# A change to a kernel

A Trainium2 kernel in Tile. Each change is traced through the code before it is run; then its result is given, and at the end why.

## The inputs

From the reference program:

~~~python
kernel_name = 'mk_gps_d4_gnn_r8_c858e6'
~~~

The reference program's inputs, by name, type and shape:

~~~text
x: float32 [1250, 512]
src: int32 [21250]
dst: int32 [21250]
edge_attr_2: float32 [21250, 2]
edge_weight: float32 [21250]
L0_gnn_Wl: float32 [3, 512, 512]
L0_gnn_bl: float32 [3, 512]
L0_gnn_Wr: float32 [3, 512, 512]
L0_gnn_br: float32 [3, 512]
L0_gnn_We: float32 [3, 2, 512]
L0_gnn_att: float32 [3, 512]
L0_gnn_b_out: float32 [3, 512]
L0_gnn_gamma: float32 [3, 512]
L0_gnn_beta: float32 [3, 512]
L0_mix_W_qkv: float32 [512, 1536]
L0_mix_W_out: float32 [512, 512]
L0_mix_b_out: float32 [512]
L0_ffn_gate_w: float32 [1, 512, 8]
L0_ffn_experts: float32 [8, 512, 512]
L1_gnn_W1: float32 [512, 1024]
L1_gnn_att_src1: float32 [4, 256]
L1_gnn_att_dst1: float32 [4, 256]
L1_gnn_b1: float32 [1024]
L1_gnn_W2: float32 [1024, 1024]
L1_gnn_att_src2: float32 [4, 256]
L1_gnn_att_dst2: float32 [4, 256]
L1_gnn_b2: float32 [1024]
L1_gnn_fcW: float32 [1024, 512]
L1_gnn_fcb: float32 [512]
L1_mix_Wq: float32 [512, 512]
L1_mix_Wk: float32 [512, 512]
L1_mix_Wv: float32 [512, 512]
L1_mix_W1: float32 [512, 512]
L1_mix_W2: float32 [512, 512]
L1_ffn_gate_w: float32 [8, 512]
L1_ffn_gate_b: float32 [8]
L1_ffn_sw1: float32 [2, 256, 512]
L1_ffn_sb1: float32 [2, 256]
L1_ffn_sw2: float32 [2, 512, 256]
L1_ffn_sb2: float32 [2, 512]
L1_ffn_rw1: float32 [8, 256, 512]
L1_ffn_rb1: float32 [8, 256]
L1_ffn_rw2: float32 [8, 512, 256]
L1_ffn_rb2: float32 [8, 512]
L2_gnn_W_bases: float32 [512, 256]
L2_gnn_W_comb: float32 [512, 32]
L2_gnn_b_comb: float32 [32]
L2_gnn_conv_bias: float32 [512]
L2_gnn_W_res: float32 [512, 512]
L2_gnn_b_res: float32 [512]
L2_gnn_gamma: float32 [512]
L2_gnn_beta: float32 [512]
L2_mix_W_qkv: float32 [1536, 512]
L2_mix_W_out: float32 [512, 512]
L2_mix_b_out: float32 [512]
L2_ffn_rc_w1: float32 [512, 512, 3]
L2_ffn_rc_b1: float32 [512]
L2_ffn_rc_w2: float32 [10, 512, 3]
L2_ffn_rc_b2: float32 [10]
L2_ffn_sh_w1: float32 [256, 512, 9]
L2_ffn_sh_b1: float32 [256]
L2_ffn_sh_w2: float32 [512, 256, 1]
L2_ffn_sh_b2: float32 [512]
L2_ffn_e_w1: float32 [10, 512, 256]
L2_ffn_e_b1: float32 [10, 256]
L2_ffn_e_w2: float32 [10, 256, 512]
L2_ffn_e_b2: float32 [10, 512]
L2_ffn_ln_g: float32 [512]
L2_ffn_ln_b: float32 [512]
L3_gnn_W: float32 [512, 512]
L3_gnn_b: float32 [512]
L3_mix_w_qkv: float32 [1536, 512]
L3_mix_w_out: float32 [512, 512]
L3_mix_b_out: float32 [512]
L3_ffn_Wg: float32 [512, 32]
L3_ffn_W1: float32 [32, 512, 512]
L3_ffn_b1: float32 [32, 512]
L3_ffn_W2: float32 [32, 512, 512]
L3_ffn_b2: float32 [32, 512]
~~~

## The kernel

This version passes the check below. Parts that the changes do not touch are left out, as marked.

~~~python
from collections import deque
from contextlib import ExitStack, contextmanager
from itertools import islice
import numpy as np
import concourse.bacc as bacc
import concourse.bass as bass
import concourse.tile as tile
from concourse import mybir
from concourse.bass_utils import run_bass_kernel_spmd
F32 = mybir.dt.float32
F32R = mybir.dt.float32r
BF16 = mybir.dt.bfloat16
F16 = mybir.dt.float16
I32 = mybir.dt.int32
U32 = mybir.dt.uint32
U16 = mybir.dt.uint16
U8 = mybir.dt.uint8
AF = mybir.ActivationFunctionType
ALU = mybir.AluOpType
AX = mybir.AxisListType
N = 1250
D = 512
NT = 10
NP = NT * 128
LAST = N - (NT - 1) * 128
E = 21250
E2 = E + N
EC = 176
ED = 168
RT = 29
RUN = 512
BN = 107
NB = 12
CB = 8
GE = 4
NG = 55
T = NG * GE
BR = 120
WR = (NB - 1) * BN + BR
FG = 4 * NB - 1
FT = FG * GE
BW = 4 * 27
PAIRS = ((0, 6, 0), (6, 9, 1), (9, 16, 2))
QN = 27
QK = 3
QC = 2 * QK
QP = 32
SIGNS = 20
ROOM = 15 * 128
ROOM_LAST = 11 * 128
BIG = 2.0 ** 100
SLICES = ((0, 512), (512, 512), (1024, 256))
CSL = ((0, 417), (417, 417), (834, 416))
CAP = 98
def rows(t):
    return LAST if t == NT - 1 else 128
class Net:
    def __init__(self, ctx, tc, I):
        self.tc, self.nc, self.I = tc, tc.nc, I
        nc = self.nc
        self.const = ctx.enter_context(tc.tile_pool(name="const", bufs=1))
        self.dram = ctx.enter_context(
            tc.tile_pool(name="dram", bufs=1, space=bass.MemoryType.DRAM))
        self.sm = ctx.enter_context(tc.tile_pool(name="small", bufs=2))
        self.mv = self.const.tile([128, NT, 2], F32, name="mvx")
        self.rs = self.const.tile([128, NT], F32, name="rsx")
        self.known = set()
        self._evac = 0
        c = self.const
        self.x = c.tile([128, NT, D], F32, name="x")
        self.ones = c.tile([128, 128], F32, name="ones")
        nc.vector.memset(self.ones, 1.0)
        ji = c.tile([128, 128], F32, name="iota_free")
        nc.gpsimd.iota(ji, pattern=[[1, 128]], base=0, channel_multiplier=0,
                       allow_small_or_imprecise_dtypes=True)
        self.iota = ji
        pi = c.tile([128, 1], F32, name="iota_part")
        nc.gpsimd.iota(pi, pattern=[[0, 1]], base=0, channel_multiplier=1,
                       allow_small_or_imprecise_dtypes=True)
        self.part = pi
        self.ident = c.tile([128, 128], F32, name="ident")
        nc.vector.tensor_scalar(self.ident, ji, pi, None, op0=ALU.is_equal)
        self.identb = c.tile([128, 128], BF16, name="identb")
        nc.vector.tensor_copy(self.identb, self.ident)
        self.tri = c.tile([128, 128], F32, name="tri")
# ... lines 86 to 90 left out
        self.rin = self.dram.tile([RT * 128, D], F32, name="routed_in")
        self.rout = self.dram.tile([RT * 128, D], F32, name="routed_out")
        self.dummy = c.tile([128, NT], F32, name="dummy")
        nc.vector.memset(self.dummy, 0.0)
        nc.vector.tensor_scalar(self.dummy[:, NT - 1:NT], pi, float(LAST), None, op0=ALU.is_ge)
    @contextmanager
    def psum(self, mm=4, tp=4, more=0):
        with self.tc.tile_pool(name="psum", bufs=1, space=bass.MemoryType.PSUM) as self.ps:
# ... lines 99 to 101 left out
    def weights(self, w=4, b=5):
        with self.tc.tile_pool(name="weights", bufs=w) as self.wp, \
                self.tc.tile_pool(name="biases", bufs=b) as self.bp:
# ... lines 105 to 207 left out
    def gather(self, out, table, idx):
        self.nc.gpsimd.indirect_dma_start(
            out=out, out_offset=None, in_=table,
            in_offset=bass.IndirectOffsetOnAxis(ap=idx, axis=0),
            bounds_check=table.shape[0] - 1, oob_is_err=False)
# ... lines 213 to 222 left out
    def count_edges(self):
        nc, c = self.nc, self.const
        self.given = c.tile([128, NB], F32, name="given")
        self.before = c.tile([128, NB], F32, name="before")
        with self.tc.tile_pool(name="prep0", bufs=1, side="right") as t1:
# ... lines 228 to 239 left out
            signs = t1.tile([128, ED], F32, name="signs")
            ends = t1.tile([128, 3, NB], F32, name="ends")
            for q in range(3):
                nc.vector.tensor_scalar(ends[:, q, :], self.iota[:, :NB], -float(BN),
                                        0.5 - QN * (q + 1), op0=ALU.mult, op1=ALU.add)
            ends = ends.rearrange("p q b -> p (q b)")
            for i in range(SIGNS):
                nc.scalar.activation(signs, dst, AF.Sign, bias=ends[:, i:i + 1],
                                     accum_out=cnt[:, NB + 2 + i:NB + 3 + i])
            for i in range(SIGNS, 3 * NB):
                at = float(i % NB * BN + QN * (i // NB + 1))
                nc.vector.scalar_tensor_tensor(junk, dst, at, one, op0=ALU.is_ge, op1=ALU.mult,
                                               accum_out=cnt[:, NB + 2 + i:NB + 3 + i])
            for b in range(NB + 1):
                nc.vector.scalar_tensor_tensor(junk, dst, float(b * BN), one, op0=ALU.is_ge,
# ... lines 255 to 288 left out
    def prepare_edges(self):
# ... lines 290 to 293 left out
        self.srcI = c.tile([128, ng * GE], I32, name="srcI")
# ... lines 295 to 297 left out
        with self.tc.tile_pool(name="prep", bufs=1, side="right") as t1:
            start = t1.tile([128, NB], F32, name="start")
            if self.fast:
                nc.vector.tensor_scalar(start, self.iota[:, :NB], 4.0, None, op0=ALU.mult)
# ... lines 302 to 306 left out
    def place_edges(self, t1, start):
# ... lines 308 to 316 left out
        for i, x in enumerate((self.iota[:ng, :NB], start[:ng], self.given[:ng],
# ... lines 318 to 333 left out
        nc.gpsimd.iota(idx, pattern=[[1, n5]], base=0, channel_multiplier=0,
                       allow_small_or_imprecise_dtypes=True)
# ... lines 336 to 340 left out
        nc.vector.tensor_scalar(nodes, node, -1.0, float(N), op0=ALU.mult, op1=ALU.add)
# ... lines 342 to 351 left out
    def place_loops(self, t1, idx, node, nodes, place):
# ... lines 353 to 360 left out
        nc.vector.tensor_scalar(late, i, float(QP), None, op0=ALU.is_ge)
        for q in (2, 3):
            nc.vector.scalar_tensor_tensor(late, i, float(QP * q), late, op0=ALU.is_ge,
# ... lines 364 to 374 left out
    def place_groups(self, t1, start):
# ... lines 376 to 385 left out
        nc.vector.tensor_scalar(nt[:, NB - 1:], nt[:, NB - 1:], float(N - NB * BN), None,
# ... lines 387 to 394 left out
        nc.gpsimd.iota(ti, pattern=[[1, NG]], base=0, channel_multiplier=0,
                       allow_small_or_imprecise_dtypes=True)
        pm = t1.tile([128, 1], F32, name="pm")
        nc.vector.tensor_scalar(pm, self.part, float(BN), None, op0=ALU.is_ge)
# ... lines 399 to 409 left out
        for b in range(NB):
# ... lines 411 to 416 left out
            if b:
                nc.vector.scalar_tensor_tensor(block, ti, start[:, b:b + 1], block,
                                               op0=ALU.is_ge, op1=ALU.add)
# ... lines 420 to 426 left out
    def take_edges(self, t1, edgeI, node, m1, at):
# ... lines 428 to 450 left out
        self.local = self.dram.tile([NB, 4 * n5], BF16, name="local")
# ... lines 452 to 455 left out
    def sort_edges(self, t1, start):
        nc = self.nc
        tab = self.dram.tile([128 * T, 6], F32, name="edge_table")
        with self.tc.tile_pool(name="sort", bufs=1) as p:
# ... lines 460 to 480 left out
            for b in range(1, NB + 1):
                nc.vector.tensor_scalar(ge[:, b, :], dst, float(b * BN), None, op0=ALU.is_ge)
# ... lines 483 to 495 left out
            base = p.tile([128, NB], F32, name="base")
            nc.vector.tensor_scalar(base, start, 128.0 * GE, -1.0, op0=ALU.mult, op1=ALU.add)
            nc.vector.tensor_tensor(base, base, before, op=ALU.add)
# ... lines 499 to 501 left out
            for b in range(NB):
                nc.vector.scalar_tensor_tensor(tmp, inc[:, b, :], base[:, b:b + 1], eq[:, b, :],
# ... lines 504 to 521 left out
    def onehot_steps(self):
        nc = self.nc
        self.nbt = self.dram.tile([self.ng, BW if self.fast else 128, 128 * GE],
                                  U8 if self.fast else BF16, name="nbt")
        self.oht = self.dram.tile([self.ng, 128, 128 * GE], BF16, name="oht")
        self.stab = self.dram.tile([NP, 12], F32, name="stab")
        if self.fast:
            self.hbt = self.dram.tile([NB, 128, QC * 128], BF16, name="hbt")
            self.nbl = self.dram.tile([NB, BW, 128], U8, name="nbl")
        with self.tc.tile_pool(name="oh", bufs=2) as p, \
                self.tc.tile_pool(name="oh1", bufs=1) as p1:
# ... lines 533 to 543 left out
            for g in range(self.groups):
                ohb = p.tile([128, GE, 128], BF16, tag="ohb", name="ohb")
                nc.vector.tensor_tensor(
                    ohb, self.iota.unsqueeze(1).to_broadcast([128, GE, 128]),
# ... lines 548 to 550 left out
                if self.fast:
# ... lines 552 to 561 left out
                    if last:
                        new = p.tile([128, 12], F32, tag="acc", name="acc", bufs=3)
                        nc.vector.tensor_copy(new, m4)
                        self.store_block(nc.sync, self.stab, b, new)
# ... lines 566 to 585 left out
    def mark_rows(self, p, p1):
# ... lines 587 to 590 left out
        nc.vector.tensor_scalar(off, self.part, float(QP), None, op0=ALU.is_ge)
        for q in (2, 3):
            nc.vector.scalar_tensor_tensor(off, self.part, float(QP * q), off, op0=ALU.is_ge,
# ... lines 594 to 598 left out
        nc.vector.tensor_scalar(off, off, float(QN), -1000.0, op0=ALU.is_ge, op1=ALU.mult)
        nc.vector.tensor_tensor(row, row, off, op=ALU.add)
        two = p1.tile([128, 3], F32, name="two")
        nc.vector.tensor_scalar(two[:, 2:], self.part, 2.0 * QN, -2.0 * QN, op0=ALU.is_ge,
# ... lines 603 to 614 left out
        for b in range(NB):
            src = at.pop(b)
# ... lines 617 to 639 left out
    def mean_edges(self):
        nc = self.nc
        self.eat = self.dram.tile([10, self.ng * GE * 128], F32, name="eat")
        mtab = self.dram.tile([RUN + NP + RUN, 2], F32, name="mtab")
        with self.tc.tile_pool(name="mean", bufs=1) as p1:
# ... lines 645 to 669 left out
                at = 128 * GE - n
                parts = [(QP * q, QP * q + QP, QN * q) for q in range(4)] if self.fast else \
                    ((0, n, 0),)
                for lo, hi, m in parts:
                    one = p1.tile([self.ng, n], F32, tag="mgl", name="mgl")[:, :hi - lo]
                    nc.vector.tensor_tensor(one, mg[:, m:m + hi - lo, i], self.loops[:, lo:hi],
                                            op=ALU.mult)
                    nc.vector.tensor_tensor(f[:, at + lo:at + hi], f[:, at + lo:at + hi], one,
                                            op=ALU.add)
                hi = p1.tile([self.ng, 128 * GE], F32R, name="hi%d" % i)
                nc.scalar.copy(hi, f)
                lo = p1.tile([self.ng, 128 * GE], F32R, name="lo%d" % i)
                nc.vector.tensor_tensor(lo, f, hi.bitcast(F32), op=ALU.subtract)
                for j, x in enumerate((hi, hi, lo, lo)):
                    nc.sync.dma_start(self.eat[4 * i + j].rearrange("(g e) -> g e", g=self.ng),
                                      x.bitcast(F32))
            one = p1.tile([self.ng, 128 * GE], F32, name="one")
            nc.vector.memset(one, 1.0)
            for i in (8, 9):
                nc.sync.dma_start(self.eat[i].rearrange("(g e) -> g e", g=self.ng), one)
            self.turn_fields((2, 3))
    def count_steps(self):
        nc = self.nc
        p = self.count_pool
        wide = p.tile([128, NP], F16, tag="wide", name="wide", bufs=1)
        nc.gpsimd.iota(wide, pattern=[[1, NP]], base=0, channel_multiplier=0,
                       allow_small_or_imprecise_dtypes=True)
        acc = p.tile([128, NP], F32, tag="acc", name="acc", bufs=2)
        nc.vector.memset(acc, 0.0)
        for g in range(NG):
            ohb = p.tile([128, GE, 128], BF16, tag="ohb", name="ohb", bufs=3)
            nc.sync.dma_start(ohb.rearrange("p j e -> p (j e)"), self.oht[g])
            sums = []
            for i, (s, n) in enumerate(SLICES):
                sums.append((self.tp([128, n]) if i < 2 else self.mm([128, n]), s, n))
            for j in range(GE):
                ohs = p.tile([128, NP], BF16, tag="ohs", name="ohs", bufs=2)
                nc.vector.tensor_scalar(ohs, wide, self.rec[:, g * GE + j, 0:1], None,
                                        op0=ALU.is_equal)
                for m, s, n in sums:
                    nc.tensor.matmul(m, lhsT=ohb[:, j, :], rhs=ohs[:, s:s + n],
                                     start=j == 0, stop=j == GE - 1)
            new = p.tile([128, NP], F32, tag="acc", name="acc", bufs=2)
            for m, s, n in sums:
                nc.vector.scalar_tensor_tensor(new[:, s:s + n], acc[:, s:s + n],
                                               self.same[:, g:g + 1], m,
                                               op0=ALU.mult, op1=ALU.add)
# ... lines 717 to 722 stand in the diff
        wide = p.tile([128, N + 1], F16, tag="wide", name="wide")
        nc.gpsimd.iota(wide, pattern=[[1, N + 1]], base=-1, channel_multiplier=0,
                       allow_small_or_imprecise_dtypes=True)
        at = p.tile([128, self.ng * GE], F32, tag="at", name="at")
        nc.vector.tensor_scalar(at, self.rec[:, :, 0], -1.0, 0.5, op0=ALU.mult, op1=ALU.add)
# ... lines 728 to 739 stand in the diff
                nc.vector.tensor_scalar(o, wide, self.rec[:, t, 0:1], 2.0, op0=ALU.is_ge,
                                        op1=ALU.mult)
            elif signs:
                nc.scalar.activation(o, wide, AF.Sign, bias=at[:, t:t + 1])
            else:
                nc.vector.tensor_scalar(o, wide, self.rec[:, t, 0:1], None, op0=ALU.is_equal)
            made[i] = o
        for i in range(2):
            make(i)
        for i, (b, g, j) in enumerate(tiles):
            if i + 2 < len(tiles):
                make(i + 2)
            first = i == 0 or tiles[i - 1][0] != b
            last = i + 1 == len(tiles) or tiles[i + 1][0] != b
            if first:
                sums = [(self.more([128, n]), s, n) for s, n in slices]
            o = made.pop(i)
            for m, s, n in sums:
                nc.tensor.matmul(m, lhsT=hot[g][:, j, :], rhs=o[:, s:s + n], start=first,
                                 stop=last)
            if last:
                new = p.tile([128, NP], F16, tag="acc", name="acc")
                nc.vector.memset(new[:, N:], 0.0)
                if signs:
                    half = p.tile([128, N + 1], F32, tag="half", name="half")
                    for m, s, n in sums:
                        nc.scalar.activation(half[:, s:s + n], m, AF.Copy, scale=0.5)
                    nc.vector.tensor_tensor(new[:, :N], half[:, 1:], half[:, :N],
                                            op=ALU.subtract)
                else:
                    for m, s, n in sums:
                        c = s == 0
                        nc.scalar.copy(new[:, s - 1 + c:s - 1 + n], m[:, int(c):])
                self.store_block(nc.sync, self.ctab, b, new)
            yield
    def count(self, n=1):
        for _ in range(n):
            next(self.counting, None)
    def linear_attention_steps(self, xn, xT, w_qkv, w_out, b_out, qscale, finish, added=None,
                               need=None, ws=None):
        nc = self.nc
        HT = NT // 2
        def phi(out, psum):
            r = tmp.tile([128, D], F32, tag="r", name="r")
            nc.scalar.activation(r, psum, AF.Relu, scale=-1.0)
            nc.scalar.activation(r, r, AF.Exp, scale=-1.0)
            nc.vector.scalar_tensor_tensor(out, psum, 0.0, r, op0=ALU.max, op1=ALU.add)
        with self.tc.tile_pool(name="la", bufs=1) as p, \
                self.tc.tile_pool(name="latmp", bufs=2) as tmp:
# ... lines 789 to 840 left out
            for i in range(NT + 2):
# ... lines 842 to 858 left out
                if 1 <= i <= NT:
                    qT = tmp.tile([128, 4, 128], F32, tag="qT", name="qT")
                    self.transpose_tile(qT, Q.pop(i - 1))
                    QT[i - 1] = qT
                yield
                if i >= 2:
                    t = i - 2
                    self.add_to_x(t, self.nat(QT.pop(t), kvo, 0))
# ... lines 867 to 869 left out
    def gatv2(self, cur):
        nc, I = self.nc, self.I
        W = D + 1
        with self.tc.tile_pool(name="gat", bufs=3) as p, \
                self.tc.tile_pool(name="gatw", bufs=2) as pw:
            state = {}
            def prepare(k):
                L = {}
                L["tl"] = self.dram.tile([NP, W], F32, name="xl%d" % k)
                L["tr"] = self.dram.tile([WR + 8, 2, D], F32, name="xr%d" % k)
                L["H"] = self.dram.tile([NP, W], F32, name="h%d" % k)
# ... lines 881 to 933 left out
            def edges(L):
# ... lines 935 to 940 left out
                def load(g):
                    xl = p.tile([128, GE, W], F32, tag="xl", name="xl", bufs=6)
                    for j in range(GE):
                        t = g * GE + j
                        self.gather(xl[:, j, :], L["tl"][:, :], self.srcI[:, t:t + 1])
# ... lines 946 to 974 left out
                def logits(i):
                    g, j = divmod(i, GE)
                    d = G[g]
                    s = M.pop(i)
# ... lines 979 to 1025 left out
                def combine(g):
                    d = G.pop(g)
# ... lines 1028 to 1101 left out
    def store_block(self, engine, table, b, src):
        R = min(BN, NP - b * BN)
        for lo, hi in ((0, 96), (96, R)):
            engine.dma_start(table[b * BN + lo:b * BN + hi], src[lo:hi])
    def gat_vectors(self, k, pool):
        nc, I = self.nc, self.I
        L = {"k": k, "pool": pool}
        L["tl"] = self.dram.tile([NP, D + 1], F32, name="xl%d" % k)
        L["tr"] = self.dram.tile([NP + 16, 2, D], F32, name="xr%d" % k)
        L["ends"] = self.dram.tile([10, D], F32, name="xe%d" % k)
        L["vb"] = self.dram.tile([2, D], F32, name="vb%d" % k)
# ... lines 1113 to 1115 left out
    def gat_weights(self, L, p):
# ... lines 1117 to 1139 left out
        nc.vector.tensor_scalar(sign[:4], self.part[:4], 3.0, None, op0=ALU.is_ge)
# ... lines 1141 to 1215 left out
    def gatv2_fast(self, L, xtab):
        nc, I = self.nc, self.I
        with self.tc.tile_pool(name="gat", bufs=2) as p, self.weights(2, 1):
# ... lines 1219 to 1222 left out
            for k in range(3):
                otab = self.dram.tile([NP, D], F32, name="x%d" % (k + 1))
# ... lines 1225 to 1227 left out
    def gat_layer(self, L, p, xtab, otab, big):
# ... lines 1229 to 1252 left out
        def load(g):
# ... lines 1254 to 1256 left out
            for j in range(GE - plain):
                t = g * GE + j
                self.gather(xl[:, j, :], L["tl"][:, :], self.srcI[:, t:t + 1])
# ... lines 1260 to 1331 left out
        def logits(i):
            g, j = divmod(i, GE)
            d = G[g]
            s = M.pop(i)
# ... lines 1336 to 1342 left out
        def tiles(b):
# ... lines 1344 to 1411 left out
        def mix(b, k):
            def rows_of(t):
                return G[4 * b + t // GE]["xl"][:, t % GE, :D]
            def f():
# ... lines 1416 to 1418 left out
                n = tiles(b)
# ... lines 1420 to 1435 left out
        def finish(b):
            d = B.pop(b)
# ... lines 1438 to 1443 left out
            nc.vector.scalar_tensor_tensor(h, d["y"], r, cur.pop(b),
# ... lines 1445 to 1532 left out
        late.extend((1, f) for f in L.pop("rest", ()))
# ... lines 1534 to 1598 left out
    def run(self, fast):
# ... lines 1600 to 1602 left out
        with self.tc.tile_pool(name="arm", bufs=1) as self.arm:
# ... lines 1604 to 1622 left out
    def layer0_ffn_to_layer1_attn(self):
        fast = self.fast
        count_ctx = ExitStack()
        def count_pool():
            self.count_pool = count_ctx.enter_context(
                self.tc.tile_pool(name="count", bufs=1, side="right"))
        self.ctab = self.dram.tile([NP, NP], F16 if fast else F32, name="ctab")
        with self.tc.tile_pool(name="l1a", bufs=1) as p:
            xnT = p.tile([128, 4, NP], F32, name="xnT")
            with self.tc.tile_pool(name="l1b", bufs=1) as pb:
                xn = pb.tile([128, NT, D], F32, name="xn")
                with self.weights(), self.psum(3, 2, 3) if fast else self.psum():
                    count_pool()
                    self.counting = self.count_blocks(range(CB), True) if fast else iter(())
                    ws = self.layer0_ffn(xn, xnT)
                    self.count(NB * 16)
                    count_ctx.close()
                    count_pool()
                    if fast:
                        steps = islice(self.count_blocks(range(CB, NB), False), 3, None, 4)
# ... lines 1643 to 1648 left out
            with self.psum(2, 2, 4), self.tc.tile_pool(name="l1g", bufs=1, side="right") as pg:
                self.gat_dense(xnT, pg)
    def layer0_attn(self):
        nc, I = self.nc, self.I
        with self.tc.tile_pool(name="l0", bufs=1) as p:
            xn = p.tile([128, NT, D], F32, name="xn")
            with self.tc.tile_pool(name="edge", bufs=1, side="right") as pe:
# ... lines 1656 to 1658 left out
                with self.tc.tile_pool(name="l0t", bufs=1) as pt:
                    xnT = pt.tile([128, 4, NP], F32, name="xnT")
                    self.turn_fields(range(6))
                    nc.vector.tensor_copy(self.srcI, self.rec[:, :, 0])
# ... lines 1663 to 1665 left out
                        lambda o, d: nc.vector.tensor_scalar(o, d, 1e-6, None, op0=ALU.add))
                    for _ in self.onehot_steps():
                        next(steps, None)
                    self.mean_edges()
                    for _ in steps:
                        pass
            self.gatv2(xn)
    def layer0_attn_fast(self):
        nc, I = self.nc, self.I
        xtab = self.dram.tile([NP, D], F32, name="x0")
        with self.tc.tile_pool(name="gat0", bufs=1) as pv:
            self.gat_first(pv, xtab)
    def gat_first(self, pv, xtab):
        nc, I = self.nc, self.I
        L = self.gat_vectors(0, pv)
        with self.tc.tile_pool(name="l0", bufs=1) as p, \
                self.tc.tile_pool(name="l0tab", bufs=2) as pt:
            xn = p.tile([128, NT, D], F32, name="xn")
            xnT = p.tile([128, 4, NP], F32, name="xnT")
            with self.tc.tile_pool(name="edge", bufs=1, side="right") as pe, \
                    self.weights(), self.psum(4, 3, 1):
                self.edge_pool = pe
                for _ in self.gat_weights(L, pt):
                    pass
                self.prepare_edges()
                for t in range(NT):
                    self.ready(t)
                for t in range(NT):
                    self.norm_tile(t, xn[:, t, :])
                    nc.scalar.dma_start(xtab[t * 128:(t + 1) * 128, :], xn[:, t, :])
                    self.transpose_tile(xnT[:, :, t * 128:(t + 1) * 128], xn[:, t, :])
                self.turn_fields(range(6))
                nc.vector.tensor_copy(self.srcI, self.rec[:, :, 0])
                attention = self.linear_attention_steps(
                    xn, xnT, I["L0_mix_W_qkv"], I["L0_mix_W_out"], I["L0_mix_b_out"], 1.0,
                    lambda o, d: nc.vector.tensor_scalar(o, d, 1e-6, None, op0=ALU.add))
                next(attention)
                def steps():
                    for t in range(NT):
                        for i, f in enumerate(self.gat_tables(
                                L, pt, t, lambda c: xnT[:, c, t * 128:(t + 1) * 128],
                                self.mm)):
                            f()
                            if i % 5 == 4:
                                yield
                    yield from attention
                steps = steps()
                for i, _ in enumerate(self.onehot_steps()):
# ... lines 1714 to 1719 stand in the diff
        with self.psum(4, 2, 1):
            self.gatv2_fast(L, xtab)
    def load_x(self, src):
        nc = self.nc
        nc.vector.memset(self.x[:, NT - 1, :], 0.0)
        main = (NT - 1) * 128
        nc.sync.dma_start(self.x[:, :NT - 1, :],
                          src[:main, :].rearrange("(t p) d -> p t d", p=128))
        nc.sync.dma_start(self.x[:LAST, NT - 1, :], src[main:, :])
    def layer0_ffn(self, xn, xnT):
        nc, I = self.nc, self.I
        M = N // 8
        RM = NP // 8
        buf = self.buf
        obuf = self.dram.tile([8 * RM, D], F32, name="l0moe_out")
        with self.tc.tile_pool(name="l0f", bufs=1) as p, \
                self.tc.tile_pool(name="l0ft", bufs=2, side="right") as tmp:
            g1 = ExitStack()
            pg = g1.enter_context(self.tc.tile_pool(name="l0g", bufs=1))
            for t in range(NT):
                self.norm_tile(t, xn[:, t, :])
                self.transpose_tile(xnT[:, :, t * 128:(t + 1) * 128], xn[:, t, :])
                self.count(1)
            gw = pg.tile([128, 4, 8], F32, name="gw")
            nc.sync.dma_start(gw, I["L0_ffn_gate_w"][0].rearrange("(k p) n -> p k n", p=128))
            K = pg.tile([128, NT, 8], F32, name="K")
            nc.vector.memset(K[:, NT - 1, :], 0.0)
            for t in range(NT):
                r = rows(t)
                g = self.nat(xnT, gw, t, n=8)
                nc.vector.tensor_scalar(K[:r, t, :], g[:r], 1e-10, None, op0=ALU.max)
            for it in range(8):
                tot = self.tp([128, NT * 8])
                nc.tensor.matmul(tot, lhsT=self.ones, rhs=K.rearrange("p t e -> p (t e)"),
                                 start=True, stop=True)
                cs = tmp.tile([128, 8], F32, tag="cs", name="cs")
                nc.vector.tensor_reduce(cs, tot.rearrange("p (t e) -> p e t", e=8), AX.X, ALU.add)
                nc.vector.reciprocal(cs, cs)
                nc.vector.tensor_tensor(K, K, cs.unsqueeze(1).to_broadcast([128, NT, 8]),
                                        op=ALU.mult)
                rs = tmp.tile([128, NT], F32, tag="rsum", name="rsum")
                nc.vector.tensor_reduce(rs, K, AX.X, ALU.add)
                nc.vector.tensor_tensor(rs, rs, self.dummy, op=ALU.add)
                nc.vector.reciprocal(rs, rs)
                nc.vector.tensor_tensor(K, K, rs.unsqueeze(2).to_broadcast([128, NT, 8]),
                                        op=ALU.mult)
                self.count(1)
            KT = pg.tile([8, NP], F32, name="KT")
            for t in range(NT):
                q = self.tp([8, 128])
                nc.tensor.transpose(q, K[:, t, :], self.ident)
                nc.vector.tensor_copy(KT[:, t * 128:(t + 1) * 128], q)
            work = [KT[:, :N]]
            for i in range(2):
                w = pg.tile([8, N], F32, name="work%d" % i)
                work.append(w)
            cur = 0
            for i in range(0, M, 8):
                m8 = tmp.tile([8, 8], F32, tag="m8", name="m8")
                nc.vector.max(m8, work[cur])
                if M - i < 8:
                    nc.vector.memset(m8[:, M - i:], -1.0)
                nxt = 1 if cur != 1 else 2
                nc.vector.match_replace(out=work[nxt], in_to_replace=m8, in_values=work[cur],
                                        imm_value=-1.0)
                cur = nxt
                self.count(2)
            sel = pg.tile([8, 2, NP], F32, name="sel")
            nc.vector.memset(sel[:, :, N:], 0.0)
            nc.vector.tensor_tensor(sel[:, 1, :N], work[cur], KT[:, :N], op=ALU.not_equal)
            nc.vector.scalar_tensor_tensor(sel[:, 0, :N], KT[:, :N], 0.5, sel[:, 1, :N],
                                           op0=ALU.is_gt, op1=ALU.mult)
            nc.vector.memset(KT, 1.0)
            base = pg.tile([8, 1], F32, name="base")
            nc.vector.tensor_scalar(base, self.part[:8], float(RM), None, op0=ALU.mult)
            inc = pg.tile([8, NP], F32, name="inc")
            nc.vector.tensor_tensor_scan(inc, KT, sel[:, 0, :], 0.0, op0=ALU.mult, op1=ALU.add)
            self.count(8)
            slots = pg.tile([40, NP], F32, name="slots")
            nc.gpsimd.memset(slots, 0.0)
            nc.vector.scalar_tensor_tensor(slots[:8], inc, base, sel[:, 0, :],
                                           op0=ALU.add, op1=ALU.mult)
            nc.vector.tensor_copy(slots[32:40], sel[:, 1, :])
            q = self.tp([128, NT, 40])
            for t in range(NT):
                nc.tensor.transpose(q[:, t, :], slots[:, t * 128:(t + 1) * 128],
                                    self.ident[:40, :40])
            cnt = p.tile([128, NT], F32, name="cnt")
            nc.vector.tensor_reduce(cnt, q[:, :, 32:40], AX.X, ALU.add)
            nc.vector.tensor_scalar(cnt, cnt, 1.0, None, op0=ALU.add)
            nc.vector.reciprocal(cnt, cnt)
            place = p.tile([128, NT, 2], F32, name="place")
            nc.vector.tensor_reduce(place[:, :, 0], q[:, :, 0:8], AX.X, ALU.max)
            nc.vector.tensor_reduce(place[:, :, 1], q[:, :, 0:8], AX.X, ALU.add)
            nc.vector.tensor_tensor(place[:, :, 1], place[:, :, 1], place[:, :, 0],
                                    op=ALU.subtract)
            none = p.tile([128, NT, 2], F32, name="none")
            nc.vector.tensor_scalar(none, place, 0.0, None, op0=ALU.is_equal)
            G = p.tile([128, NT, 2], F32, name="G")
            nc.vector.tensor_scalar(G, none, -1.0, 1.0, op0=ALU.mult, op1=ALU.add)
            nc.vector.tensor_tensor(G, G, cnt.unsqueeze(2).to_broadcast([128, NT, 2]),
                                    op=ALU.mult)
            nc.vector.tensor_scalar(place, place, -1.0, None, op0=ALU.add)
            nc.vector.scalar_tensor_tensor(place, none, 65536.0, place, op0=ALU.mult,
                                           op1=ALU.add)
            putI = p.tile([128, NT, 2], I32, name="putI")
            nc.vector.tensor_copy(putI, place)
            nc.vector.tensor_scalar(place, place, float(8 * RM - 1), None, op0=ALU.min)
            getI = p.tile([128, NT, 2], I32, name="getI")
            nc.vector.tensor_copy(getI, place)
            for t in range(NT):
                for j in range(2):
                    self.scatter(buf, putI[:, t, j:j + 1], xn[:, t, :], "l0moe")
            self.count_even = True
            self.count(56)
            g1.close()
            g1 = ExitStack()
# ... lines 1837 to 1858 left out
            with self.tc.manual_schedule(engines={mybir.EngineType.Pool}):
                for t in range(NT):
                    for j in range(2):
                        g = tmp.tile([128, D], F32, tag="g", name="g", bufs=6)
                        self.gather(g, obuf[:, :], getI[:, t, j:j + 1])
# ... lines 1864 to 1867 left out
                    self.count(1)
# ... lines 1869 to 1871 left out
    def clear(self, p):
        nc = self.nc
        self.buf = self.dram.tile([NP, D], F32, name="l0moe_in")
# ... lines 1875 to 1878 left out
        for t in range(RT):
            nc.sync.dma_start(self.rin[t * 128:(t + 1) * 128, :], zero)
            if t >= (2 * N + 8 * 127) // 128:
                nc.sync.dma_start(self.rout[t * 128:(t + 1) * 128, :], zero)
    def clear_places(self, p):
        nc = self.nc
        self.rin3 = self.dram.tile([32 * CAP, D + 2], F32, name="routed_in3")
        self.gtab = self.dram.tile([NP + 128, 4], F32, name="gates3")
# ... lines 1887 to 1890 left out
        nc.gpsimd.iota(zero[:, D:D + 1].bitcast(I32), pattern=[[0, 1]], base=NP,
                       channel_multiplier=1)
# ... lines 1893 to 1898 left out
    def global_attention(self, xn, xnT, ws, steps):
        nc, I = self.nc, self.I
        with self.tc.tile_pool(name="ga", bufs=3) as big, \
                self.tc.tile_pool(name="ga1", bufs=1) as p1, \
                self.tc.tile_pool(name="gatmp", bufs=2) as tmp:
# ... lines 1904 to 1910 left out
            for f in range(4):
# ... lines 1912 to 1914 left out
                nc.vector.tensor_reduce(mx[:, f:f + 1], kT[:, f, :N], AX.X, ALU.max)
                nc.vector.tensor_scalar(mx[:, f:f + 1], mx[:, f:f + 1], -1.0, None, op0=ALU.mult)
                nc.scalar.activation(kT[:, f, :N], kT[:, f, :N], AF.Exp, bias=mx[:, f:f + 1],
# ... lines 1918 to 1974 left out
    def load_counts(self, p, C, ntab, t):
        nc = self.nc
        dt = self.ctab.dtype
        if t == 0:
            self.ctabT = self.dram.tile([NT, 128, NP], U16, name="ctabT")
# ... lines 1980 to 1995 left out
    def gat_dense(self, xnT, pg):
# ... lines 1997 to 2001 left out
        ntab = self.dram.tile([NP, NP], BF16, name="ntab")
# ... lines 2003 to 2014 left out
        def fetch(q):
            layer, h, k, nm = names(q)
            cols = slice(h * 256, (h + 1) * 256)
            w = pg.tile([128, 8, 258], F32, tag="w", name="w", bufs=2)
            nc.sync.dma_start(w[:, :k, :256],
                              I[nm[0]][:, cols].rearrange("(k p) n -> p k n", p=128))
            att = pg.tile([128, 2, 256], F32, tag="att", name="att", bufs=1)
            for i in range(2):
                nc.sync.dma_start(att[:, i, :], I[nm[1 + i]][h].unsqueeze(0)
                                  .to_broadcast([128, 256]))
            bias = pg.tile([128, 258], F32, tag="bias", name="bias", bufs=2)
            nc.gpsimd.memset(bias[:, 256:], 0.0)
            nc.sync.dma_start(bias[:, :256], I[nm[3]][cols].unsqueeze(0)
                              .to_broadcast([128, 256]))
            ws[q] = w, att, bias
        def products(q):
            layer, h, k, nm = names(q)
            w, att, bias = ws.pop(q)
# ... lines 2033 to 2040 left out
            if q < 7:
                fetch(q + 1)
# ... lines 2043 to 2061 left out
        def largest(q):
# ... lines 2063 to 2070 left out
            for t in range(NT):
                neg = p.tile([128, NP], BF16, tag="neg", name="neg", bufs=2)
                nc.sync.dma_start(neg, ntab[t * 128:(t + 1) * 128, :])
                junk = p.tile([128, N], BF16, tag="junk", name="junk", bufs=1)
                nc.vector.tensor_tensor_reduce(out=junk, in0=ar[:, :N], in1=neg[:, :N],
# ... lines 2076 to 2144 left out
        def layer(first, beside):
# ... lines 2146 to 2151 left out
            for i, (q, k, s) in enumerate(steps):
# ... lines 2153 to 2166 left out
                e = E.pop((q, k, s))
# ... lines 2168 to 2182 left out
        fetch(0)
# ... lines 2184 to 2188 left out
        with self.tc.tile_pool(name="lc", bufs=2) as pc:
# ... lines 2190 to 2195 left out
        with self.tc.tile_pool(name="gd", bufs=1) as p:
# ... lines 2197 to 2223 left out
    def top2(self, p, v):
# ... lines 2225 to 2233 left out
        for j in range(2):
            o = p.tile([128, n], F32, tag="oh%d" % j, name="oh")
            nc.vector.tensor_scalar(o, self.iota[:, :n], f8[:, j:j + 1], None, op0=ALU.is_equal)
# ... lines 2237 to 2253 left out
    def top2_all(self, p, v):
# ... lines 2255 to 2257 left out
        nc.vector.tensor_scalar(back, self.iota[:, :n], -1.0, float(n), op0=ALU.mult,
# ... lines 2259 to 2280 left out
    def route(self, p, ohs, rows_in, keep):
# ... lines 2282 to 2304 left out
        tiles = p.tile([128, n], F32, name="tiles")
        nc.vector.tensor_copy(tiles, ni)
        end = p.tile([128, n], F32, name="end")
        nc.vector.tensor_tensor_scan(end, self.ones[:, :n], tiles, 0.0, op0=ALU.mult,
                                     op1=ALU.add)
        start = p.tile([128, n], F32, name="start")
        nc.vector.tensor_tensor(start, end, tiles, op=ALU.subtract)
        base = p.tile([128, n], F32, name="base")
        nc.vector.tensor_scalar(base, start, 128.0, None, op0=ALU.mult)
        place = p.tile([128, NT, n], F32, name="place")
        nc.vector.tensor_tensor(place, pre[:, :NT, :], rank, op=ALU.add)
        nc.vector.tensor_tensor(place, place, base.unsqueeze(1).to_broadcast([128, NT, n]),
# ... lines 2317 to 2334 left out
        for e in range(1, n):
            nc.vector.scalar_tensor_tensor(expert, self.iota[:1, :RT], start[:1, e:e + 1],
                                           expert, op0=ALU.is_ge, op1=ALU.add)
# ... lines 2338 to 2341 left out
    def experts(self, table, n, rowI, act, bufs=4, beside=None):
        nc = self.nc
        ntiles = (2 * N + n * 127) // 128
        with self.tc.tile_pool(name="ex", bufs=2) as p, \
# ... lines 2346 to 2359 left out
            for i in range(ntiles):
                xe, w = xes.pop(0), ws.pop(0)
# ... lines 2362 to 2400 left out
        steps = tail[:-1] + [arrive, turn]
# ... lines 2402 to 2411 left out
    def layer1_ffn(self):
        nc, I = self.nc, self.I
        keep = self.begin_tail("l1t")
        with self.tc.tile_pool(name="l1f", bufs=1) as p, \
                self.tc.tile_pool(name="l1ft", bufs=2) as tmp:
# ... lines 2417 to 2486 left out
        def fetch(t):
            for j in range(2):
                gs[t, j] = keep.tile([128, D], F32, tag="g", name="g", bufs=6)
                self.gather(gs[t, j], self.rout[:, :], getI[:, t, j:j + 1])
        def add(t):
            for j in range(2):
                self.add_scaled(t, gs.pop((t, j)), gates[:, t, j:j + 1])
            self.ready(t)
        self.tail = [fetch, add]
    def both_added(self):
        count = [0] * NT
        def added(t):
            count[t] += 1
            if count[t] == 2:
                self.ready(t)
        return added
    def layer2_attn(self):
# ... lines 2504 to 2506 left out
        with self.tc.tile_pool(name="l2", bufs=1) as p:
# ... lines 2508 to 2520 left out
            with self.tc.tile_pool(name="egc", bufs=2) as tmp, \
                    self.tc.tile_pool(name="egc1", bufs=1) as p1:
# ... lines 2523 to 2612 left out
    def begin_convs(self):
# ... lines 2614 to 2631 left out
        def ahead(n=3):
            while order and len(G) < n:
                piece(*order.pop(0))
        self.ahead, self.piece_tile = ahead, piece_tile
        ahead(1)
    def layer2_ffn(self):
# ... lines 2638 to 2640 left out
        with self.tc.tile_pool(name="l2f", bufs=1) as p:
# ... lines 2642 to 2645 left out
            nc.vector.memset(lgT[:, N:], 0.0)
            with ExitStack() as es:
# ... lines 2648 to 2652 left out
                def conv(src, f, off, taps, put, bank):
                    gs = [G.pop((src.tensor.name, f, j)) for j in range(taps // 3)]
# ... lines 2655 to 2687 left out
                with self.tc.tile_pool(name="l2x", bufs=1) as px:
# ... lines 2689 to 2710 left out
                rc = cp1.tile([128, 4, N + 2], F32, name="rc")
                nc.vector.memset(rc[:, :, 0:1], 0.0)
                nc.vector.memset(rc[:, :, N + 1:], 0.0)
                for f in range(4):
                    def gelu(y, m0, n, i):
                        o = rc[:, f, 1:1 + N].rearrange("p (m two) -> p two m", two=2)
# ... lines 2717 to 2774 left out
                nc.vector.memset(sh[:, :, N:], 0.0)
                last = []
                def shared():
                    for f in range(2):
                        def silu(y, m0, n, i):
                            o = sh[:, f, :N].rearrange("p (m two) -> p two m", two=2)
# ... lines 2781 to 2805 left out
                def beside(i):
                    for _ in range(14 if i < 0 else 0 if 5 <= i < 8 else 2):
                        if next(steps, self) is self and left and i >= 23:
                            second(left.pop(0))
# ... lines 2810 to 2824 left out
        pg = self.tails.enter_context(self.tc.tile_pool(name="l2g", bufs=6, side="right"))
        gs = {}
        def fetch(t):
            for j in range(2):
                gs[t, j] = pg.tile([128, D], F32, tag="g", name="g")
                self.gather(gs[t, j], self.rout[:, :], getI[:, t, j:j + 1])
        def add_rows(t):
            for j in range(2):
                nc.vector.scalar_tensor_tensor(z[:, t, :], gs.pop((t, j)), ev[:, t, j:j + 1],
# ... lines 2834 to 2845 left out
        self.tail = [fetch, add_rows, scale, add]
    def gcn_scales(self):
# ... lines 2848 to 2857 left out
        if self.fast:
            dtab = self.dram.tile([NB * BN], F32, name="dinv")
# ... lines 2860 to 2866 left out
    def layer3_attn(self):
        nc, I = self.nc, self.I
        added = self.both_added()
        with self.tc.tile_pool(name="l3", bufs=1) as p:
# ... lines 2871 to 2877 left out
            th = self.dram.tile([NP, D], F32, name="gcn_h")
            H = self.dram.tile([NP, D], F32, name="gcn_sum")
            dinv = self.dinv
            w = self.weight(I["L3_gnn_W"], 4, D)
            keep = self.tails.enter_context(
                self.tc.tile_pool(name="gcn0", bufs=2, side="right"))
# ... lines 2884 to 2889 left out
            with self.tc.tile_pool(name="gcn", bufs=2) as tmp:
# ... lines 2891 to 2901 left out
                def fetch(t):
                    hs = tmp.tile([128, D], F32, tag="hs", name="hs", bufs=8)
                    self.gather(hs, th[:, :], self.srcI[:, t:t + 1])
                    W[t] = hs
                def split(t):
                    hs = W.pop(t)
# ... lines 2908 to 2913 left out
                    nc.vector.tensor_scalar(oh, self.iota, self.rec[:, t, 1:2], None,
# ... lines 2915 to 2925 left out
                tiles = list(range(NT))
                T = self.groups * GE
                for t in range(6):
                    fetch(t)
                split(0)
                for g in range(self.groups):
# ... lines 2932 to 2938 left out
                    for j in range(GE):
                        t = g * GE + j
                        if t + 6 < T:
                            fetch(t + 6)
                        if t + 1 < T:
                            split(t + 1)
                        oh, hl = HL.pop(t)
# ... lines 2946 to 2949 left out
                    if self.fast and last:
# ... lines 2951 to 2955 left out
                        self.store_block(nc.scalar, H, b, new)
                    if self.fast and k == 2 and tiles and (tiles[0] + 1) * 128 <= g // 4 * BN:
                        add(tiles.pop(0))
# ... lines 2959 to 2964 left out
                for i, _ in enumerate(steps):
                    if tiles and i:
                        add(tiles.pop(0))
                for t in tiles:
                    add(t)
    def layer3_ffn(self):
        nc, I = self.nc, self.I
        NE, ROWS = 32, 32 * CAP
        with self.tc.tile_pool(name="l3f", bufs=1) as p, \
                self.tc.tile_pool(name="l3w", bufs=7) as pw, \
                self.tc.tile_pool(name="l3ft", bufs=2) as tmp:
# ... lines 2976 to 2986 left out
            nc.gpsimd.iota(xn[:, :, D].bitcast(I32), pattern=[[128, NT]], base=0,
                           channel_multiplier=1)
# ... lines 2989 to 3020 left out
            with self.tc.tile_pool(name="l3r", bufs=1) as pr1:
# ... lines 3022 to 3039 left out
                nc.vector.scalar_tensor_tensor(
                    pre, self.iota[:, :NE].unsqueeze(1).to_broadcast([128, NT, NE]), float(CAP),
# ... lines 3042 to 3058 left out
                nc.vector.tensor_tensor(
                    prod, ohs[0], self.iota[:, :NE].unsqueeze(1).to_broadcast([128, NT, NE]),
# ... lines 3061 to 3097 left out
            def fetch(e):
                gates[e] = tmp.tile([CAP, 4], F32, tag="g", name="g", bufs=8)
                self.gather(gates[e], self.gtab[:, :], tok[:, e:e + 1])
            for e in range(5):
                fetch(e)
            for e in range(NE):
# ... lines 3104 to 3107 left out
                if e + 5 < NE:
                    fetch(e + 5)
                g = gates.pop(e)
# ... lines 3111 to 3140 left out
def layout(inputs):
# ... lines 3142 to 3144 left out
    src[:E], dst[:E] = a.pop("src"), a.pop("dst")
    src[E:E2] = dst[E:E2] = np.arange(N)
    edata = np.zeros((n, 4), np.float32)
    edata[:E, 0:2] = a.pop("edge_attr_2")
    edata[:E, 2] = 1.0
    edata[:E, 3] = a.pop("edge_weight")
# ... lines 3151 to 3160 left out
    for name in ("L1_mix_Wq", "L1_mix_Wk", "L1_mix_Wv", "L1_mix_W2",
                 "L1_ffn_gate_w", "L1_ffn_sw1", "L1_ffn_sw2", "L1_ffn_rw1", "L1_ffn_rw2",
                 "L2_mix_W_qkv", "L2_mix_W_out", "L3_mix_w_qkv", "L3_mix_w_out"):
        a[name + "T"] = np.swapaxes(a.pop(name), -1, -2)
# ... lines 3165 to 3170 left out
    a["L1_ffn_table"] = table(a.pop("L1_ffn_rw1T"), a.pop("L1_ffn_rb1"), a.pop("L1_ffn_rw2T"))
    a["L2_ffn_table"] = table(a.pop("L2_ffn_e_w1"), a.pop("L2_ffn_e_b1"), a.pop("L2_ffn_e_w2"))
    a["L2_ffn_rc_w1p"] = (a.pop("L2_ffn_rc_w1").reshape(4, 128, 4, 128, 3)
                          .transpose(0, 3, 4, 2, 1).reshape(4, 128, 12, 128))
    a["L2_ffn_rc_w2p"] = (a.pop("L2_ffn_rc_w2").reshape(10, 4, 128, 3)
                          .transpose(2, 3, 1, 0).reshape(128, 12, 10))
    a["L2_ffn_sh_w1p"] = (a.pop("L2_ffn_sh_w1").reshape(2, 128, 4, 128, 9)
                          .transpose(0, 3, 4, 2, 1).reshape(2, 128, 36, 128))
    a["L2_ffn_sh_w2T"] = a.pop("L2_ffn_sh_w2")[:, :, 0].T
    w3 = np.stack([a.pop("L3_ffn_W1"), a.pop("L3_ffn_W2")], 1)
    a["L3_ffn_Wp"] = (w3.reshape(64, 4, 128, D).transpose(0, 2, 1, 3).reshape(64, 128, 4 * D))
    a["L3_ffn_b1p"] = a.pop("L3_ffn_b1").reshape(32, 4, 128).transpose(2, 0, 1)
    return {k: np.ascontiguousarray(v) for k, v in a.items()}
def kernel(**inputs):
# ... lines 3185 to 3200 left out
    return r.results[0]["out"][:N]
~~~

## The check

Each version is built for the chip and then run in the instruction-level simulator with its race detector on. The run must end, and the outputs must be finite and agree with the reference within bounds. A version can fail by a data race, a semaphore race, a deadlock, NaN or inf, wrong values, a read of memory that it has not written, or a refusal by the build. The simulator fills memory that was never written with NaN and refuses most reads of bytes that still belong to an earlier tile. Tile gives a tile its slot at its first write; tiles of one tag take their slots in the order in which the code first writes them, while other ready work may be reordered; a deadlock over slots is found when the kernel is built. The race detector takes semaphore waits and drains, with what follows from them, as order. Queue order serves between TensorE's matmuls and transposes, except in the row-tile case below; on another engine it does not order a compute instruction's write after an earlier compute instruction's read, whatever the distance. It also counts as data races, when nothing orders them, two engines on one PSUM bank and 32-partition quadrant, reads included; two matmuls from different row tiles of one tiling mode into one bank and quadrant; and two Pool instructions in which different Q7 cores both read or both write the same 16 partitions, the cores being counted from each operand's start partition. A wait on an engine's compute instruction covers its earlier compute instructions. Most reads of SBUF or PSUM bytes last written under another tensor's name are refused, padding included.

## Change 1, to the kernel above

~~~diff
--- before.py
+++ after.py
@@ -717,6 +717,20 @@
             self.scatter(self.ctab, self.lastI[:, g:g + 1], new, "ctab")
             acc = new
             yield
+    def step_rows(self, p, t):
+        nc = self.nc
+        if t == 0:
+            self.steps = self.dram.tile([NP, N + 1], BF16, name="steps")
+            self.step_wide = p.tile([128, N + 1], F16, tag="stepw", name="stepw", bufs=1)
+            nc.gpsimd.iota(self.step_wide, pattern=[[1, N + 1]], base=-1, channel_multiplier=0,
+                           allow_small_or_imprecise_dtypes=True)
+            self.step_row = p.tile([128, NT], F32, tag="stepr", name="stepr", bufs=1)
+            nc.gpsimd.iota(self.step_row, pattern=[[128, NT]], base=0, channel_multiplier=1,
+                           allow_small_or_imprecise_dtypes=True)
+        o = p.tile([128, N + 1], BF16, tag="steps", name="steps")
+        nc.vector.tensor_scalar(o, self.step_wide, self.step_row[:, t:t + 1], 2.0, op0=ALU.is_ge,
+                                op1=ALU.mult)
+        self.store_block(nc.sync, self.steps, t, o)
     def count_blocks(self, blocks, signs):
         nc, p = self.nc, self.count_pool
         self.count_even = False
@@ -728,12 +742,25 @@
         slices = [(0, 512), (512, 512), (1024, N + 1 - 1024)]
         tiles = [(b, g, j) for b in blocks for g in range(4 * b, min(4 * b + 4, FG))
                  for j in range(GE)]
-        made, hot = {}, {}
+        made, hot, fetched = {}, {}, {}
+        def fetch(i):
+            b, g, j = tiles[i]
+            o = p.tile([128, N + 1], BF16, tag="ohg", name="ohg", bufs=3)
+            t = g * GE + j
+            self.gather(o, self.steps[:, :], self.srcI[:, t:t + 1])
+            fetched[i] = o
         def make(i):
             b, g, j = tiles[i]
             if j == 0:
                 hot[g] = p.tile([128, GE, 128], BF16, tag="ohb", name="ohb", bufs=3)
                 nc.sync.dma_start(hot[g].rearrange("p j e -> p (j e)"), self.oht[g])
+            if signs and not self.count_even:
+                for k in range(i + 1, min(i + 5, len(tiles))):
+                    if tiles[k][2] % 2 and k not in fetched:
+                        fetch(k)
+            if i in fetched:
+                made[i] = fetched.pop(i)
+                return
             o = p.tile([128, N + 1], BF16, tag="ohs", name="ohs", bufs=3 + signs)
             t = g * GE + j
             if signs and self.count_even and j % 2:
@@ -1714,6 +1741,8 @@
                     next(steps, None)
                     if i == 20:
                         self.clear(pt)
+                    if 22 <= i < 42 and i % 2 == 0:
+                        self.step_rows(pt, (i - 22) // 2)
                 self.mean_edges()
                 for _ in steps:
                     pass
~~~

### Trace

1. The hunks in diff order.
   - Hunk 1 adds `step_rows(p, t)`. It makes the DRAM tile `steps` [1280, 1251] BF16, the iotas `stepw` and `stepr` (bufs=1), and the tag `steps` (pool default bufs), then stores through `store_block`.
   - Hunk 2 adds `fetch(i)` in `count_blocks`: tag `ohg`, bufs=3, [128, 1251] BF16, filled by an indirect gather from `self.steps` at `self.srcI`.
   - Hunk 2 also changes `make(i)`, which prefetches odd-`j` tiles up to four ahead while `signs and not self.count_even`, and uses a fetched tile instead of computing one.
   - Hunk 3 calls `step_rows(pt, (i - 22) // 2)` for even i from 22 to 40, beside `onehot_steps`.

2. Is the new row arithmetic legal and equivalent? The iota in `step_wide` has base -1, so it runs from -1 to 1249, and every such integer is exact in F16. `step_row[:, t]` is 128t + p in F32, a [P, 1] scalar read at its own dtype. `op0=ALU.is_ge, op1=ALU.mult` with 2.0 gives 0 or 2, exact in BF16. For a source s, neighbouring columns then differ by 2 exactly at column s. The old Sign form gives -1 or +1, with the same difference of 2. `half[:, 1:]` minus `half[:, :N]` after the 0.5 scale is therefore unchanged, provided the fetched row is the row of source s. The formula closes on that condition.

3. Do the trips cover t = 0 to 9? i = 22 gives t = 0, i = 30 gives t = 4 and i = 40 gives t = 9. The loop over `self.onehot_steps()` contains `for g in range(self.groups)`. Its yields are left out, but FG = 47 groups is consistent with reaching i = 40. Even with all ten calls made, the destination of each store still has to be checked.

4. Where does each call store? The line is `self.store_block(nc.sync, self.steps, t, o)`. The helper is printed: `R = min(BN, NP - b * BN)`, then `for lo, hi in ((0, 96), (96, R))`, then `engine.dma_start(table[b * BN + lo:b * BN + hi], src[lo:hi])`. BN is 107, not 128.
   - t = 0: R = 107. Rows 0 to 106 receive partitions 0 to 106, with scalar values 0 to 106. These are right.
   - t = 1: rows 107 to 213 receive partitions 0 to 106, whose scalar values are 128 to 234. Row 107 holds the step of 128.
   - t = 4: rows 428 to 534 hold the steps of 512 to 618.
   - t = 9: R = min(107, 1280 - 963) = 107. Rows 963 to 1069 hold the steps of 1152 to 1258.

   Partitions 107 to 127 of every `o` are never stored, and table rows 1070 to 1279 receive no write at all. The table is indexed by node, so it has both displaced rows and an unwritten tail.

5. Does anything else write rows 1070 to 1279 of `steps`? The tile is created in `step_rows` as a fresh name in the `dram` pool. The printed lines contain no memset or other store to it. `self.clear(pt)` makes `buf` under the name "l0moe_in" and writes zero into `rin` and `rout`, which are other tensors. No printed line initialises the tail.

6. Does the gather reach that tail? `self.gather(o, self.steps[:, :], self.srcI[:, t:t + 1])` takes one row per partition by source id. `nc.vector.tensor_copy(self.srcI, self.rec[:, :, 0])` gives it the source nodes. `bounds_check=table.shape[0] - 1` is 1279, so indices 1070 to 1249 are in range and are not suppressed. Sources belong to any of the 1250 nodes. The blocks counted with signs are `range(CB)`, 8 of 12 destination blocks, and destination does not restrict source. About 180/1250, or 14%, of ordinary edges name an unwritten row if sources are spread evenly. A fetched tile of 128 edges would then have about 18 such rows.

7. Are the fetches active before `count_even` changes? The first `count_blocks(range(CB), True)` sets `self.count_even = False` on entry. `make(0)` sees k = 1 to 4 and fetches tiles 1 and 3; `make(1)` fetches 5. In `layer0_ffn`, `self.count_even = True` comes only after the scatters. Before that come NT calls of `count(1)`, 8 more, `count(2)` for each of 20 trips, and `count(8)`: 66 steps. Dozens of odd tiles are therefore consumed through gathered rows. The path is met.

8. Could the `ohg` slots deadlock first? At odd i, `make(i)` fetches i+4 while i-2, i and i+2 hold the three slots. Slot i-2 is freed by `nc.tensor.matmul(m, lhsT=hot[g][:, j, :], rhs=o[:, s:s + n], ...)` for tile i-2, written later in the code. That matmul reads its own already gathered tile and `hot`, neither of which depends on gather i+4. The Pool queue waits and TensorE advances, so no cycle forms. Window k starts at i+1, so no popped tile is fetched twice, and leftover fetched tiles are still taken by `if i in fetched` after `count_even` changes.

9. Is the early return harmful? The `hot[g]` load for j == 0 precedes it, and only odd `j` is fetched, so the one-hot operand is always loaded. The matmul operands stay BF16 by BF16 with the old slices.

10. Are the stores ordered before the gathers? Both use the Tile DRAM tile `steps`, so Tile tracks the write and the read and adds the semaphore waits. The Trainium skill says of DMAs that a dependent DMA must wait on the earlier one's completion semaphore; that wait is available here for the written rows, but cannot supply unwritten ones.

11. Space: `ohg` adds 3 × 2502 bytes per partition in the count pool, and `pt` gains two `steps` slots plus `stepw` and `stepr`. The surrounding totals are left out, so no overflow can be shown.

12. Ranking. The displaced rows of step 4 would give finite wrong counts. Earlier in cause, the gather reads table rows 1070 to 1249, which nothing has written; they hold the NaN fill. The forecast is a failure by reading never-written memory, with NaN as its visible trace and the wrong rows behind it.

Verdict before the run: it reads memory that it has not written, or goes out of bounds (chance of passing: 3 in 100).

### Result

The version produced NaN or inf.

~~~text
NonfiniteError: steps_1155 has 17514 nan elements, 10.9375% of the runs that the gather moves
~~~

## Trying a fix

Steps 4 to 6 found this: `store_block` strides by 107, leaving rows 1070 to 1279 of `steps` unwritten. The 17514 NaNs in `steps_1155` are 14 whole rows of 1251 elements. Against one gather's 128 rows, that is the message's 10.9375%.

~~~diff
--- before.py
+++ after.py
@@ -731,5 +731,5 @@
         nc.vector.tensor_scalar(o, self.step_wide, self.step_row[:, t:t + 1], 2.0, op0=ALU.is_ge,
                                 op1=ALU.mult)
-        self.store_block(nc.sync, self.steps, t, o)
+        nc.sync.dma_start(self.steps[t * 128:(t + 1) * 128, :], o)
     def count_blocks(self, blocks, signs):
         nc, p = self.nc, self.count_pool
~~~

Ten stores of 128 rows cover all 1280 rows exactly once, and row 128t + p holds the step of node 128t + p. Sources up to 1279 then read written bytes, with zeros in rows 1250 and above. The store adds no space. What remains is the omitted trip count, which must reach 40, and any slot or timing fault that the NaNs hid. Padded indices are likely in range, since layer 3 already gathers with `srcI`. Chance of passing: 88 in 100.

The patched version passed the check.

The patched version passed, so the build, the slots and the outputs hold with every row stored at its own node's index; it was not run on a chip. The patch cures the fault and gives up no part of the change. The trip count reaching 40 and the range of padded indices rested on left-out lines, as the forecast said; the pass bears out the trip count. The early fetches were not tested alone.

## Why change 1 failed

The deciding rule comes from the code's two strides: a table that `srcI` indexes by node needs row 128t + p to hold that node's step, but `store_block` places row p of call t at 107t + p. Before the change, `make` computed each `o` on chip from `self.rec`, and the printed calls of the helper store destination blocks of 107 nodes.

A chip would be harmed (not run): rows 107 to 1069 hold other nodes' steps by the code's arithmetic, and rows from 1070 hold whatever DRAM contained.

The trace in hindsight. Steps 4 to 6 decided it and hold: the stride of 107 against 128, the unwritten tail, and sources reaching it. Step 12 called it a never-written read with NaN as its visible trace, which is what the run reported.

Recounted: t = 9 writes rows 963 to 1069; 180/1250 is 14.4%, about 18 rows per tile; 10 + 8 + 40 + 8 = 66 steps. Step 6's estimate assumed evenly spread sources, so one gather may well hold fewer.

Step 3 leaned on left-out yields, and step 11 left space open. The failing run already got past the build, slots and space, and the pass of the patched version confirms both steps. The message says nothing of the displaced rows; the same one-line patch removes them.

To carry over. When a change fills a lookup table through an existing store helper, compare the helper's row stride and row count with the numbering of the source rows and of the indices that will read the table.
